# A change to a kernel

A Trainium2 kernel in Tile for eight cores. Each change is traced through the code before it is run; then its result is given, and at the end why.

## The inputs

From the reference program:

~~~python
kernel_name = 'mk_adaln_ffn_d2_seqx_r8_6ee376'
~~~

The reference program's inputs, by name, type and shape, before any split over the cores:

~~~text
x: bfloat16 [32, 128, 128]
fside_BxS_0: bfloat16 [32, 128]
cond_1024: bfloat16 [32, 128]
L0_cond_coeffs: bfloat16 [3, 3, 3]
L0_ffn_Wg: bfloat16 [128, 8]
L0_ffn_bg: bfloat16 [8]
L0_ffn_W1: bfloat16 [8, 128, 256]
L0_ffn_b1: bfloat16 [8, 256]
L0_ffn_W2: bfloat16 [8, 256, 128]
L0_ffn_b2: bfloat16 [8, 128]
L1_cond_Wx: bfloat16 [128, 128]
L1_cond_Wh: bfloat16 [128, 128]
L1_cond_b: bfloat16 [128]
L1_ffn_ln_scale: bfloat16 [128]
L1_ffn_ln_bias: bfloat16 [128]
L1_ffn_gate_w: bfloat16 [8, 128]
L1_ffn_Wg: bfloat16 [8, 128, 256]
L1_ffn_Wu: bfloat16 [8, 128, 256]
L1_ffn_Wd: bfloat16 [8, 256, 128]
L1_ffn_sWg: bfloat16 [128, 256]
L1_ffn_sWu: bfloat16 [128, 256]
L1_ffn_sWd: bfloat16 [256, 128]
~~~

## The kernel

This version passes the check below.

~~~python
import numpy as np
import ml_dtypes
from concourse import mybir
F32 = mybir.dt.float32
BF = mybir.dt.bfloat16
FP16 = mybir.dt.float16
AF = mybir.ActivationFunctionType
OP = mybir.AluOpType
AX = mybir.AxisListType
E = 8
D = 128
NB = 32
W = 2 * NB
SWEEPS = 5
TOL = 2.0 ** -9
POOL_E = (4, 5)
def input_shard_spec():
    b = ("core_a", "core_b", "hbm")
    return {
        "x": (b, None, None),
        "fside_BxS_0": (b, None),
        "cond_1024": (b, None),
    }
def _bc(ap, n):
    return ap.unsqueeze(len(ap.shape)).to_broadcast(list(ap.shape) + [n])
def _top2_gates(nc, pool, pre, lg, inv_t, eps, gt, w):
    v = nc.vector
    t3 = lambda n: pool.tile([128, 2, E], F32, name=pre + n)
    t2 = lambda n: pool.tile([128, 2], F32, name=pre + n)
    z, s2, rd = t2("z"), t2("s2"), t2("rd")
    mx, d, th, sel, den, ex, es = (t3(n) for n in "mx d th sel den ex es".split())
    for r in range(2):
        v.max(out=mx[:, r, :], in_=lg[:, r, :])
    yield
    w.tensor_tensor(d[:], lg, _bc(mx[:, :, 0], E), OP.subtract)
    yield
    v.tensor_tensor(sel[:], lg, _bc(mx[:, :, 1], E), OP.is_ge)
    yield
    nc.scalar.activation(th[:], d[:], AF.Tanh, scale=0.5 * inv_t)
    yield
    v.tensor_scalar(den[:], th[:], -1.0, 1.0, OP.mult, OP.add)
    yield
    v.reciprocal(den[:], den[:])
    w.tensor_scalar(ex[:], th[:], 1.0, None, OP.add)
    yield
    w.tensor_tensor(ex[:], ex[:], den[:], OP.mult)
    yield
    w.tensor_tensor(es[:], ex[:], sel[:], OP.mult)
    yield
    v.tensor_reduce(z[:], ex[:], AX.X, OP.add)
    v.tensor_reduce(s2[:], es[:], AX.X, OP.add)
    yield
    v.scalar_tensor_tensor(rd[:], z[:], float(eps), s2[:], OP.mult, OP.add)
    yield
    v.reciprocal(rd[:], rd[:])
    yield
    w.tensor_tensor(gt, es[:], _bc(rd[:], E), OP.mult)
    yield
def kernel(tc, ins, outs):
    nc = tc.nc
    out = outs[0]
    v, s, pe, g = nc.vector, nc.scalar, nc.tensor, nc.gpsimd
    const_np = np.zeros((128, 152), ml_dtypes.bfloat16)
    const_np[:, :128] = np.eye(128)
    mask_np = np.zeros((128, 12), np.float32)
    for n in range(4):
        for a in range(3):
            for b in range(3):
                r = n * 9 + a * 3 + b
                mask_np[r, 0:4] = (a >= 1, a == 0, a == 2, a != 2)
                mask_np[r, 4:8] = (b >= 1, b == 0, b == 2, b != 2)
                mask_np[r, 8 + n] = 1
    const_np[:, 128:152] = mask_np.view(ml_dtypes.bfloat16)
    const_d = nc.inline_tensor(const_np, "constbf")
    with tc.sbuf_pool(name="const", bufs=1) as cp, tc.sbuf_pool(name="work", bufs=1) as wp, \
            tc.sbuf_pool(name="rot", bufs=3) as rp, tc.psum_pool(name="ps", bufs=1) as pp:
        def bank(i, shape=(128, 512), dt=F32, name="bk"):
            return pp.tile(list(shape), dt, name=name, tag=f"k{i}", bufs=1)
        s.preload_act_table(AF.Gelu)
        f, c = ins["fside_BxS_0"], ins["cond_1024"]
        FC = [cp.tile([36, 128], BF, name=f"FC{i}") for i in range(2)]
        nc.sync.dma_start(out=FC[1][:], in_=c[:, :].unsqueeze(1).to_broadcast([4, 9, 128]))
        CT = cp.tile([128, 152], BF, name="CT")
        nc.scalar.dma_start(out=CT[:], in_=const_d[:])
        nc.sync.dma_start(out=FC[0][:], in_=f[:, :].unsqueeze(1).to_broadcast([4, 9, 128]))
        I = CT[:, 0:128]
        mk = CT[0:36, 128:152].bitcast(F32)
        cf = cp.tile([36, 3], BF, name="cf")
        nc.gpsimd.dma_start(
            out=cf[:], in_=ins["L0_cond_coeffs"][:, :, :].rearrange("a b c -> (a b) c").unsqueeze(0).to_broadcast([4, 9, 3])
        )
        X = [cp.tile([128, 2, D], BF, name=f"X{h}") for h in range(2)]
        xv_ = [ins["x"][2 * h:2 * h + 2, :, :].flatten().rearrange("(p r d) -> p r d", p=128, r=2) for h in range(2)]
        Wx = cp.tile([128, 128], BF, name="Wx")
        Wh = cp.tile([128, 128], BF, name="Wh")
        nc.scalar.dma_start(out=X[0][:], in_=xv_[0])
        nc.scalar.dma_start(out=Wx[:], in_=ins["L1_cond_Wx"][:, :])
        dz = cp.tile([128, 512], BF, name="dz")
        v.memset(dz[:], 0.0)
        bpad = cp.tile([128, 128], BF, name="bpad")
        v.memset(bpad[:], 0.0)
        bgp = cp.tile([128, 2, E], BF, name="bgp")
        v.memset(bgp[:], 0.0)
        nc.gpsimd.dma_start(out=bpad[0:1, :], in_=ins["L1_cond_b"][:].unsqueeze(0))
        nc.gpsimd.dma_start(out=X[1][:], in_=xv_[1])
        W1 = cp.tile([128, E, 256], BF, name="W1")
        W2 = cp.tile([128, E, 2, D], BF, name="W2")
        w1v = ins["L0_ffn_W1"][:, :, :].rearrange("e d h -> d e h")
        w2v = ins["L0_ffn_W2"][:, :, :].rearrange("e (p c) d -> p e c d", c=2)
        b1r = cp.tile([8, 256], BF, name="b1r")
        b2r = cp.tile([8, D], BF, name="b2r")
        nc.sync.dma_start(out=Wh[:], in_=ins["L1_cond_Wh"][:, :])
        nc.sync.dma_start(out=W1[:, 0:4, :], in_=w1v[:, 0:4, :])
        nc.sync.dma_start(out=b1r[:], in_=ins["L0_ffn_b1"][:, :])
        nc.sync.dma_start(out=W2[:, 0:4], in_=w2v[:, 0:4])
        nc.sync.dma_start(out=W1[:, 4:8, :], in_=w1v[:, 4:8, :])
        nc.sync.dma_start(out=W2[:, 4:8], in_=w2v[:, 4:8])
        nc.sync.dma_start(out=b2r[:], in_=ins["L0_ffn_b2"][:, :])
        Wg0 = cp.tile([128, E], BF, name="Wg0")
        nc.gpsimd.dma_start(out=Wg0[:], in_=ins["L0_ffn_Wg"][:, :])
        nc.gpsimd.dma_start(out=bgp[0:1, :, :], in_=ins["L0_ffn_bg"][:].unsqueeze(0).to_broadcast([2, E]).unsqueeze(0))
        hc4 = cp.tile([4, 128], BF, name="hc4")
        nc.gpsimd.dma_start(out=hc4[:], in_=c[:, :])
        gwr = cp.tile([8, 128], BF, name="gwr")
        nc.gpsimd.dma_start(out=gwr[:], in_=ins["L1_ffn_gate_w"][:, :])
        lnr = cp.tile([2, 128], BF, name="lnr")
        nc.gpsimd.dma_start(out=lnr[0:1, :], in_=ins["L1_ffn_ln_scale"][:].unsqueeze(0))
        nc.gpsimd.dma_start(out=lnr[1:2, :], in_=ins["L1_ffn_ln_bias"][:].unsqueeze(0))
        Wg = cp.tile([128, 9, 256], BF, name="Wg")
        Wu = cp.tile([128, 9, 256], BF, name="Wu")
        Wd = cp.tile([128, 9, 2, D], BF, name="Wd")
        nc.gpsimd.dma_start(out=Wg[:, 8, :], in_=ins["L1_ffn_sWg"][:, :])
        nc.gpsimd.dma_start(out=Wu[:, 8, :], in_=ins["L1_ffn_sWu"][:, :])
        nc.gpsimd.dma_start(out=Wd[:, 8], in_=ins["L1_ffn_sWd"][:, :].rearrange("(p c) d -> p c d", c=2))
        nc.gpsimd.dma_start(out=Wg[:, 0:8, :], in_=ins["L1_ffn_Wg"][:, :, :].rearrange("e d h -> d e h"))
        nc.gpsimd.dma_start(out=Wu[:, 0:8, :], in_=ins["L1_ffn_Wu"][:, :, :].rearrange("e d h -> d e h"))
        nc.gpsimd.dma_start(out=Wd[:, 0:8], in_=ins["L1_ffn_Wd"][:, :, :].rearrange("e (p c) d -> p e c d", c=2))
        e0 = cp.tile([128, 128], BF, name="e0")
        v.memset(e0[:], 0.0)
        v.memset(e0[0:1, :], 1.0)
        ones16 = cp.tile([128, 256], BF, name="ones16")
        v.memset(ones16[:], 1.0)
        one1 = cp.tile([128, 1], F32, name="one1")
        v.memset(one1[:], 1.0 / 128)
        mh = cp.tile([128, 2], F32, name="mh")
        g.memset(mh[:], -0.5)
        m128 = cp.tile([128, 128], F32, name="m128")
        g.memset(m128[:], 1.0 / 128)
        F36 = cp.tile([36, 3, 128], BF, name="F36")
        G36 = cp.tile([36, 2, 256], BF, name="G36")
        b1T = cp.tile([128, 2, 8], F32, name="b1T")
        h0T = cp.tile([128, 4], FP16, name="h0T")
        class Half:
            pass
        a, b = Half(), Half()
        for h, z in enumerate((a, b)):
            z.h = h
            z.xT = cp.tile([128, 256], BF, name=f"xT{h}")
            z.dW = cp.tile([128, 256], BF, name=f"dW{h}")
            z.gt0 = cp.tile([128, 2, E], F32, name=f"gtA{h}")
            z.gt1 = cp.tile([128, 2, E], F32, name=f"gtB{h}")
            z.yT = cp.tile([128, 256], BF, name=f"yT{h}")
            z.xp = cp.tile([128, 256], FP16, name=f"xp{h}")
            z.H = cp.tile([128, 256], FP16, name=f"H{h}")
            z.ends = [cp.tile([128, 2, NB + 1], FP16, name=f"end{h}{i}") for i in range(2)]
            z.mine = cp.tile([128, 2, D], BF, name=f"mine{h}")
            z.oes = {}
        y1 = [wp.tile([36, 128], BF, name=f"y1{i}") for i in range(2)]
        y2 = [wp.tile([36, 128], BF, name=f"y2{i}") for i in range(2)]
        def warm(n, k=0):
            wz = bank(k, name="wz")
            for _ in range(n):
                pe.matmul(wz[:], dz[:, 0:128], dz[:], start=True, stop=True)
        def powers():
            s.activation(y1[0][:], FC[0][:], AF.Identity, scale=mk[:, 0:1], bias=mk[:, 1:2])
            s.activation(y2[0][:], FC[0][:], AF.Identity, scale=mk[:, 2:3], bias=mk[:, 3:4])
            v.tensor_scalar(y1[1][:], FC[1][:], mk[:, 4:5], mk[:, 5:6], OP.mult, OP.add)
            v.tensor_scalar(y2[1][:], FC[1][:], mk[:, 6:7], mk[:, 7:8], OP.mult, OP.add)
            gtab(0)
            gtab(1)
            for i in (2, 1, 0):
                v.scalar_tensor_tensor(F36[:, i, :], y1[0][:], cf[:, i:i + 1], y2[0][:], OP.mult, OP.mult)
        def gtab(n):
            gv = G36[:, n // 2].rearrange("p (c n q) -> p n c q", c=2, n=2)[:, n % 2]
            v.scalar_tensor_tensor(gv, y1[1][:].rearrange("p (q c) -> p c q", c=2), mk[:, 8 + n:9 + n],
                                   y2[1][:].rearrange("p (q c) -> p c q", c=2), OP.mult, OP.mult)
        def transp(z):
            wps = bank((1, 4)[z.h], (128, 256), BF, name="wps")
            for r in range(2):
                pe.transpose(wps[:, r * 128:(r + 1) * 128], X[z.h][:, r, :], I)
            s.copy(z.xT[:], wps[:])
        def cond(z):
            h = z.h
            P01 = bank(6, (128, 2, 256), name="P01")
            P2 = bank(5, (128, 256), name="P2")
            for i in (2, 1, 0):
                pe.matmul(P2[:] if i == 2 else P01[:, i, :], F36[:, i, :], G36[:, h, :], start=True, stop=True)
            yield
            ta = wp.tile([128, 256], F32, name=f"ta{h}")
            v.tensor_tensor(ta[:], z.xT[:], P2[:], OP.mult)
            yield
            v.tensor_tensor(ta[:], ta[:], P01[:, 1, :], OP.add)
            yield
            v.tensor_tensor(ta[:], ta[:], z.xT[:], OP.mult)
            yield
            v.tensor_tensor(z.dW[:], ta[:], P01[:, 0, :], OP.add)
            yield
        def router0(z):
            h = z.h
            lp = bank(7, (128, 2, E), name="lp")
            pe.matmul(lp[:].rearrange("p r e -> p (r e)"), e0[:], bgp[:].rearrange("p r e -> p (r e)"), start=True,
                      stop=False, skip_group_check=True)
            for r in range(2):
                pe.matmul(lp[:, r, :], z.dW[:, r * 128:(r + 1) * 128], Wg0[:], start=False, stop=r == 1,
                          skip_group_check=True)
            lg = wp.tile([128, 2, E], F32, name=f"lg{h}")
            v.tensor_copy(lg[:], lp[:])
            yield
            yield from _top2_gates(nc, wp, f"a{h}", lg[:], 1.0 / 5.0, 1e-9, z.gt0[:], v)
            z.gb = wp.tile([128, 2, E], BF, name=f"gb0{h}")
            v.tensor_copy(z.gb[:], z.gt0[:])
            yield
        def gates_t(z):
            gTp = bank(5 if z.h == 0 else 2, (8, 256), name="gTp")
            for r in range(2):
                pe.matmul(gTp[:, r * 128:(r + 1) * 128], z.gb[:, r, :], I, start=True, stop=True)
            z.gT = wp.tile([8, 256], BF, name=f"gT{z.h}")
            v.tensor_copy(z.gT[:], gTp[:])
        def up0(z, e):
            z.u[e] = bank(e % 2, (128, 2, 256), name="u")
            z.hh[e] = rp.tile([128, 2, 256], BF, name="h0", tag="h0")
            for cc in range(2):
                pe.matmul(z.u[e][:, cc, :], W1[:, e, cc::2], z.dW[:], start=True, stop=True)
        def gelu0(z, e, cc):
            s.activation(z.hh[e][:, cc, :], z.u[e][:, cc, :], AF.Gelu, bias=b1T[:, cc, e:e + 1])
        def down0(z, e):
            if e >= 6:
                z.oe[e] = bank(((3, 4), (4, 0))[z.h][e - 6], (128, 2, D), name="oe")
                dst = z.oe[e]
            else:
                if e % 2 == 0:
                    z.oe[e] = bank(((3, 4, 2), (3, 4, 3))[z.h][e // 2], (128, 2, 2, D), name="oe")
                dst = z.oe[e - e % 2][:, e % 2]
            hh = z.hh.pop(e)
            for r in range(2):
                for cc in range(2):
                    pe.matmul(dst[:, r, :], hh[:, cc, r * 128:(r + 1) * 128], W2[:, e, cc, :],
                              start=cc == 0, stop=cc == 1)
        def prod0(z, e):
            n = 1 if e >= 6 else 2
            z.pr[e] = rp.tile([128, n, 2, D], BF, name="pr", tag="pr")
            gv_ = z.gt0[:, :, e:e + n].rearrange("p r e -> p e r")
            src = z.oe.pop(e)[:]
            v.tensor_tensor(z.pr[e][:], src.unsqueeze(1) if n == 1 else src, _bc(gv_, D), OP.mult)
        def accum0(z, e):
            if z.yp is None:
                z.yp = bank(7, (128, 256), name="yp")
            pr = z.pr.pop(e)
            for k in range(1 if e >= 6 else 2):
                for r in range(2):
                    pe.matmul(z.yp[:, r * 128:(r + 1) * 128], pr[:, k, r, :], I, start=e + k + r == 0, stop=False,
                              skip_group_check=True)
        def experts0(z):
            z.yp, z.u, z.hh, z.oe, z.pr = None, {}, {}, {}, {}
            up0(z, 0)
            yield
            prods = ({3: (0,), 4: (2,), 6: (4,)}, {4: (0,), 5: (2,), 6: (4,)})[z.h]
            for e in range(E):
                gelu0(z, e, 0)
                if e + 1 < E:
                    up0(z, e + 1)
                if e == (6, 7)[z.h]:
                    gates_t(z)
                if e == 6:
                    accum0(z, 0)
                if e == 7:
                    down0(z, 6)
                    prod0(z, 6)
                    accum0(z, 2)
                yield
                gelu0(z, e, 1)
                z.u.pop(e)
                if 0 < e < 7:
                    down0(z, e - 1)
                for p in prods.get(e, ()):
                    prod0(z, p)
                if e == 7:
                    down0(z, 7)
                    prod0(z, 7)
                yield
        def tail0(z):
            accum0(z, 4)
            yield
            pe.matmul(z.yp[:], b2r[:], z.gT[:], start=False, stop=False, skip_group_check=True)
            accum0(z, 6)
            yield
            accum0(z, 7)
            yv, pv = classes(z.yT[:]), classes(z.yp[:])
            for ch in range(2):
                v.tensor_copy(yv[:, ch], pv[:, ch])
            z.ps = sweep_bank(z, False, 5 if z.h == 0 else 2)
            yield
            for ch in range(2):
                pe.matmul(z.ps[:, 2 * ch:2 * ch + 2], Wx[:], yv[:, ch], start=False, stop=False, skip_group_check=True)
            yield
            xp = bank(6 if z.h == 0 else 1, (128, 256), name="xp")
            pe.matmul(xp[:], Wx[:], z.xT[:], start=True, stop=False)
            pe.matmul(xp[:], bpad[:], ones16[:], start=False, stop=False)
            pe.matmul(xp[:], Wx[:], z.yT[:], start=False, stop=True)
            v.tensor_scalar(z.xp[:], xp[:], 60000.0, -60000.0, OP.min, OP.max)
            yield
        def classes(ap):
            return ap.rearrange("p (c n q ch) -> p ch c n q", c=2, n=2, ch=2)
        def sweep_bank(z, stop, k):
            ps = bank(k, (128, 8, 2, NB), name="step")
            xv = classes(z.xT[:])
            for ch in range(2):
                pe.matmul(ps[:, 2 * ch:2 * ch + 2], Wx[:], xv[:, ch], start=ch == 0, stop=False, skip_group_check=True)
            pe.matmul(ps[:, 0:4], bpad[:], ones16[:], start=False, stop=stop, skip_group_check=True)
            return ps
        def cls(ap, k):
            return ap.rearrange("p (c n q ch) -> p c ch n q", c=2, n=2, ch=2)[:, k % 2, k // 2]
        def steps(z, ps, prev, last, end, mid=None):
            for k in range(4):
                if prev is not None:
                    pe.matmul(ps[:, k], Wh[:], prev, start=False, stop=True, skip_group_check=True)
                if last:
                    dst = cls(z.H[:], k)
                elif k == 3:
                    dst = end[:, :, 1:1 + NB]
                else:
                    st = rp.tile([128, 2, NB], FP16, name="st", tag=f"st{z.h}")
                    dst = st[:]
                s.activation(dst, ps[:, k], AF.Tanh)
                prev = dst
                if k == 2 and mid:
                    mid()
                yield
        def guess(z):
            yield from steps(z, sweep_bank(z, True, 2 + z.h), None, False, z.ends[1])
        def fill(z, k):
            ps = bank(k, (128, 8, 2, NB), name="step")
            xv = classes(z.xp[:])
            for ch in range(2):
                pe.matmul(ps[:, 2 * ch:2 * ch + 2], I, xv[:, ch], start=ch == 0, stop=False, skip_group_check=True)
            return ps
        def rnn(z):
            def mid():
                z.nps = fill(z, (6, 5)[w % 2])
            for w in range(SWEEPS):
                yield from steps(z, z.ps, z.ends[(w + 1) % 2][:, :, 0:NB], w == SWEEPS - 1, z.ends[w % 2],
                                 mid if w < SWEEPS - 1 else None)
                z.ps = z.nps
        def verify(zs):
            d = wp.tile([128, 2, 2, NB - 1], F32, name="vd")
            for z in zs:
                v.tensor_tensor(d[:, z.h], cls(z.H[:], 3)[:, :, 0:NB - 1], z.ends[SWEEPS % 2][:, :, 1:NB], OP.subtract)
                yield
            cn = wp.tile([128, 1], F32, name="vc")
            v.tensor_reduce(cn[:], d[:].rearrange("p h n q -> p (h n q)"), AX.X, OP.max, apply_absolute_value=True)
            v.tensor_scalar(cn[:], cn[:], TOL, None, OP.is_le)
            yield
            vp = bank(7, (1, 1), name="vp")
            pe.matmul(vp[:], cn[:], m128[:, 0:1], start=True, stop=True)
            bad = wp.tile([1, 1], mybir.dt.int32, name="bad")
            v.tensor_scalar(bad[:], vp[:], 1.0, None, OP.is_lt)
            a.flag = nc.values_load(bad[:], skip_runtime_bounds_check_because="only compared with 0")
            yield
        def redo(zs):
            with tc.If(a.flag != 0):
                for z in zs:
                    st = z.ends[SWEEPS % 2]
                    with tc.For_i(0, NB, 1):
                        ps = fill(z, 7)
                        prev = st[:, :, 0:NB]
                        for k in range(4):
                            pe.matmul(ps[:, k], Wh[:], prev, start=False, stop=True, skip_group_check=True)
                            prev = cls(z.H[:], k)
                            s.activation(prev, ps[:, k], AF.Tanh)
                        v.tensor_copy(st[:, :, 1:1 + NB], prev)
                    drain(router1(z, 7, v))
                    sa = wp.tile([128, 2, D], F32, name=f"fa{z.h}")
                    yb = bank(7, (128, 2, D), name="fy")
                    for r in range(2):
                        pe.matmul(yb[:, r, :], z.yT[:, r * 128:(r + 1) * 128], I, start=True, stop=True)
                    v.tensor_copy(sa[:], yb[:])
                    fg = wp.tile([128, 2, 256], BF, name=f"fg{z.h}")
                    ft = wp.tile([128, 2, 256], BF, name=f"ft{z.h}")
                    for e in range(9 - z.h):
                        gp = bank(7, (128, 2, 256), name="fgp")
                        for cc in range(2):
                            pe.matmul(gp[:, cc, :], Wg[:, e, cc::2], z.H[:], start=True, stop=True)
                        s.activation(fg[:], gp[:], AF.Silu)
                        up = bank(7, (128, 2, 256), name="fup")
                        for cc in range(2):
                            pe.matmul(up[:, cc, :], Wu[:, e, cc::2], z.H[:], start=True, stop=True)
                        v.tensor_tensor(ft[:], fg[:], up[:], OP.mult)
                        po = bank(7, (128, 2, D), name="fo")
                        for r in range(2):
                            for cc in range(2):
                                pe.matmul(po[:, r, :], ft[:, cc, r * 128:(r + 1) * 128], Wd[:, e, cc, :],
                                          start=cc == 0, stop=cc == 1)
                        for r in range(2):
                            if e == 8:
                                v.tensor_tensor(sa[:, r, :], sa[:, r, :], po[:, r, :], OP.add)
                            else:
                                v.scalar_tensor_tensor(sa[:, r, :], po[:, r, :], z.gt1[:, r, e:e + 1], sa[:, r, :],
                                                       OP.mult, OP.add)
                    if z.h == 0:
                        v.tensor_tensor(z.mine[:], sa[:], X[0][:], OP.add)
                        continue
                    hi, lo = fg[:, 0, :], fg[:, 1, :]
                    sv = sa[:].rearrange("p r d -> p (r d)")
                    v.tensor_copy(hi, sv)
                    v.tensor_tensor(lo, sv, hi, OP.subtract)
                    accf = z.acc[:].rearrange("p r d -> p (r d)")
                    pe.matmul(accf, I, hi, start=True, stop=False, skip_group_check=True)
                    pe.matmul(accf, I, lo, start=False, stop=False, skip_group_check=True)
                    v.memset(z.gt1[:], 0.0)
                    for p in z.pend:
                        v.memset(p[:], 0.0)
        def consts1():
            cps = bank(2, name="cps")
            gwp, lnp = cps[:, 0:8], cps[:, 8:10]
            pe.matmul(gwp, gwr[:], I[0:8, 0:8], start=True, stop=True)
            pe.matmul(lnp, lnr[:], I[0:2, 0:2], start=True, stop=True)
            gw = cp.tile([128, 8], F32, name="gw")
            v.tensor_copy(gw[:], gwp)
            ln = cp.tile([128, 2], F32, name="ln")
            v.tensor_copy(ln[:], lnp)
            gs = cp.tile([128, 8], F32, name="gs")
            v.tensor_scalar(gs[:], gw[:], ln[:, 0:1], None, OP.mult)
            lnb = cp.tile([128, 128], F32, name="lnb")
            v.tensor_copy(lnb[:], ln[:, 1:2].to_broadcast([128, 128]))
            yield
            cps = bank(3, name="cps")
            mean_p, cb_p = cps[:, 16:24], cps[:, 24:32]
            pe.matmul(mean_p, m128[:], gs[:], start=True, stop=True)
            pe.matmul(cb_p, lnb[:], gw[:], start=True, stop=True)
            gc = cp.tile([128, 8], F32, name="gc")
            v.tensor_tensor(gc[:], gs[:], mean_p, OP.subtract)
            v.tensor_copy(Rt[:, 0:8], gc[:])
            v.tensor_tensor(Rt[:, 9:17], gc[:], Rt[:, 0:8], OP.subtract)
            v.memset(Rt[:, 8:9], 1.0 / 128)
            v.tensor_copy(cb[:], cb_p)
            yield
        Rt = cp.tile([128, 17], BF, name="Rt")
        cb = cp.tile([128, 8], F32, name="cb")
        def router1(z, k, w):
            h = z.h
            hsq = wp.tile([128, 256], F32, name=f"hsq{h}")
            v.tensor_tensor(hsq[:], z.H[:], z.H[:], OP.mult)
            yield
            rl = bank(k, (128, 2, 10), name="rl")
            for r in range(2):
                cs = slice(r * 128, (r + 1) * 128)
                pe.matmul(rl[:, r, 0:9], z.H[:, cs], Rt[:, 0:9], start=r == 0, stop=False, skip_group_check=True)
                pe.matmul(rl[:, r, 0:8], z.H[:, cs], Rt[:, 9:17], start=False, stop=False, skip_group_check=True)
                pe.matmul(rl[:, r, 9:10], hsq[:, cs], one1[:], start=False, stop=r == 1, skip_group_check=True)
            yield
            rs = wp.tile([128, 2, 10], F32, name=f"rs{h}")
            s.copy(rs[:], rl[:])
            var = wp.tile([128, 2], F32, name=f"var{h}")
            w.tensor_tensor(var[:], rs[:, :, 8], rs[:, :, 8], OP.mult)
            yield
            w.tensor_tensor(var[:], rs[:, :, 9], var[:], OP.subtract)
            yield
            w.tensor_scalar(var[:], var[:], 1e-5, None, OP.add)
            yield
            g.tensor_tensor(var[:], var[:], mh[:], OP.pow)
            yield
            lg = wp.tile([128, 2, E], F32, name=f"lgb{h}")
            w.tensor_tensor(lg[:], rs[:, :, 0:8], _bc(var[:], E), OP.mult)
            yield
            w.tensor_tensor(lg[:], lg[:], cb[:].unsqueeze(1).to_broadcast([128, 2, E]), OP.add)
            yield
            yield from _top2_gates(nc, wp, f"b{h}", lg[:], 1.0, 1e-5, z.gt1[:], g)
        ORDERS = [[8] + list(range(8)), list(range(8)) + [8]]
        def g1(z, i):
            z.gp[i] = bank(((0, 2), (5, 0))[z.h][i % 2], (128, 2, 256), name="gp")
            for cc in range(2):
                pe.matmul(z.gp[i][:, cc, :], Wg[:, ORDERS[z.h][i], cc::2], z.H[:], start=True, stop=True)
        def u1(z, i):
            z.up[i] = bank((1, 3)[(i + z.h) % 2], (128, 2, 256), name="up")
            for cc in range(2):
                pe.matmul(z.up[i][:, cc, :], Wu[:, ORDERS[z.h][i], cc::2], z.H[:], start=True, stop=True)
        def experts1(z, rt):
            nxt = lambda n: [next(rt, None) for _ in range(n)]
            oe, ts, wait, pend = None, {}, [], []
            z.pend = pend
            z.gp, z.up, z.acc = {}, {}, None
            ORDER = ORDERS[z.h]
            n = len(ORDER)
            def acc():
                if z.acc is None:
                    z.acc = bank(7 if z.h == 0 else 6, (128, 2, D), name="acc")
                    for r in range(2):
                        pe.matmul(z.acc[:, r, :], z.yT[:, r * 128:(r + 1) * 128], I, start=r == 0, stop=False,
                                  skip_group_check=True)
                return z.acc
            def accum(last=False):
                p = pend.pop(0)
                accf = acc()[:].rearrange("p r d -> p (r d)")
                for k in range(2):
                    pe.matmul(accf, I, p[:, k].rearrange("p r d -> p (r d)"), start=False, stop=last and k == 1,
                              skip_group_check=True)
            def prods():
                while wait:
                    pe_, po = wait.pop(0)
                    p = rp.tile([128, 2, 2, D], BF, name="pr1", tag="pr")
                    gv_ = z.gt1[:, :, pe_ - 1:pe_ + 1].rearrange("p r e -> p e r")
                    v.tensor_tensor(p[:], po[:], _bc(gv_, D), OP.mult)
                    pend.append(p)
            def down(j):
                nonlocal oe
                e, t = ORDER[j], ts.pop(j)
                if e == 8:
                    for r in range(2):
                        for cc in range(2):
                            pe.matmul(acc()[:, r, :], t[:, cc, r * 128:(r + 1) * 128], Wd[:, e, cc, :],
                                      start=False, stop=j == n - 1 and r + cc == 2, skip_group_check=True)
                    return
                if e % 2 == 0:
                    oe = bank(4 if z.h == 0 else (2, 4)[e // 2 % 2], (128, 2, 2, D), name="oe1")
                for r in range(2):
                    for cc in range(2):
                        pe.matmul(oe[:, e % 2, r, :], t[:, cc, r * 128:(r + 1) * 128], Wd[:, e, cc, :],
                                  start=cc == 0, stop=cc == 1)
                if e % 2 == 1:
                    wait.append((e, oe))
            done = 0
            g1(z, 0)
            yield
            u1(z, 0)
            if z.h:
                acc()
            yield
            for i in range(n):
                e = ORDER[i]
                sg = rp.tile([128, 2, 256], BF, name="sg", tag="sg")
                ts[i] = rp.tile([128, 2, 256], BF, name="t1", tag="t1", bufs=4)
                s.activation(sg[:], z.gp.pop(i)[:], AF.Silu)
                if i + 1 < n:
                    g1(z, i + 1)
                nxt(0 if z.h else 1)
                yield
                if e in POOL_E:
                    us = rp.tile([128, 2, 256], BF, name="us", tag="us")
                    s.copy(us[:], z.up.pop(i)[:])
                    g.tensor_tensor(ts[i][:], sg[:], us[:], OP.mult)
                else:
                    v.tensor_tensor(ts[i][:], sg[:], z.up.pop(i)[:], OP.mult)
                if i + 1 < n:
                    u1(z, i + 1)
                if pend:
                    accum()
                lag = 2 if z.h == 0 or (i and ORDER[i - 1] in POOL_E) else 1
                while done <= i - lag:
                    down(done)
                    done += 1
                nxt(0 if z.h else 20 if i == 4 else 1)
                if i >= 4:
                    prods()
                yield
            if ORDER[-1] == 8:
                prods()
                while pend:
                    accum()
                while done < n:
                    down(done)
                    done += 1
            else:
                while done < n:
                    down(done)
                    done += 1
                prods()
                yield
                while pend:
                    accum(len(pend) == 1)
            v.tensor_tensor(z.mine[:], z.acc[:], X[z.h][:], OP.add)
            yield
        def ship(z):
            h = z.h
            every = cp.tile([128, 8, 256], BF, name=f"every{h}")
            with tc.collective(replica_groups=[list(range(8))], shared_outs=[every[:]], sems=1) as cc_:
                (recv,) = cc_.sems
                cc_.remote_dma_broadcast_einops(every[:], z.mine[:].rearrange("p r d -> p (r d)"), remote_sem=recv,
                                                repeat="R p f -> S p R f")
                cc_.wait_inc(recv, 16, acquire=[every[:]])
            ov = out[:, :, :].rearrange("(R h n) t d -> h R (n t d)", R=8, h=2)[h].rearrange("R (p f) -> p R f", p=128)
            nc.sync.dma_start(out=ov, in_=every[:])
        def step(gen, n=1):
            ok = True
            for _ in range(n):
                ok = next(gen, 0) is None
            return ok
        def drain(*gens):
            gens = list(gens)
            while gens:
                gens = [q for q in gens if step(q)]
        ET = mybir.EngineType
        with tc.manual_schedule(engines={ET.PE, ET.Activation, ET.DVE}):
            warm(8)
            powers()
            transp(a)
            ca, cb_, ga, gb = cond(a), cond(b), guess(a), guess(b)
            step(ca)
            step(ga)
            transp(b)
            step(ca)
            warm(1)
            gtab(2)
            step(ga)
            step(gb)
            step(ca)
            b1p = bank(1, (128, 2, 8), name="b1p")
            for cc in range(2):
                pe.matmul(b1p[:, cc, :], b1r[:, cc::2], I[0:8, 0:8], start=True, stop=True)
            warm(1)
            step(ga)
            step(gb)
            step(ca)
            warm(1)
            drain(ca)
            v.tensor_copy(b1T[:], b1p[:])
            step(ga)
            step(gb)
            warm(1)
            l0a, l0b = experts0(a), experts0(b)
            rt = router0(a)
            step(l0a, 1)
            step(rt, 1)
            step(l0a, 1)
            step(gb)
            gtab(3)
            step(rt, 2)
            h0p = bank(4, (128, 4), name="h0p")
            pe.matmul(h0p[:], hc4[:], I[0:4, 0:4], start=True, stop=True)
            v.tensor_scalar(h0T[:], h0p[:], 60000.0, -60000.0, OP.min, OP.max)
            for z in (a, b):
                for i in range(2):
                    g.tensor_copy(z.ends[i][:, :, 0:1], h0T[:, 2 * z.h:2 * z.h + 2].unsqueeze(2))
            step(l0a, 1)
            step(cb_)
            step(rt, 1)
            step(cb_)
            step(l0a, 1)
            step(rt, 3)
            step(cb_)
            step(rt, 2)
            step(l0a, 1)
            step(cb_)
            drain(rt)
            drain(cb_)
            rtb = router0(b)
            cs = consts1()
            while 7 not in a.u:
                step(l0a)
            step(l0a)
            step(l0b, 1)
            drain(l0a)
            ta, tb = tail0(a), tail0(b)
            ra, rb = rnn(a), rnn(b)
            step(ta)
            step(l0b, 1)
            step(ta, 2)
            step(l0b, 1)
            step(ta)
            step(ra)
            step(l0b, 1)
            step(ta)
            n = 0
            while step(l0b):
                step(ra)
                if n in (0, 1, 2, 3):
                    step(rtb, 4)
                if n == 6:
                    step(cs)
                n += 1
            drain(rtb)
            step(tb)
            step(ra)
            step(tb, 2)
            step(ra)
            step(tb)
            step(rb)
            step(ra)
            step(tb)
            for _ in range(2):
                step(rb)
                warm(1, 4)
                step(ra)
                warm(1, 4)
            step(cs)
            while step(ra):
                warm(1, 4)
                step(rb)
                warm(1, 4)
            ra_, rb_ = router1(a, 7, v), router1(b, 6, g)
            l1a, l1b = experts1(a, ra_), experts1(b, rb_)
            s.preload_act_table(AF.Silu)
            step(rb)
            step(ra_, 1)
            step(l1a, 1)
            warm(1, 4)
            step(ra_, 1)
            step(l1a, 1)
            step(ra_, 4)
            while step(rb):
                step(l1a)
            vf = verify((a, b))
            step(l1a)
            step(vf, 2)
            step(rb_, 2)
            step(l1a)
            step(vf)
            while step(l1a):
                step(rb_)
            drain(vf)
            step(l1b, 2)
            while step(rb_):
                pass
            step(l1b, 2)
            redo((a, b))
            ship(a)
            drain(l1b)
            ship(b)
~~~

## The check

Each version is built for the chip and then run in the instruction-level simulator with its race detector on. The run must end, and the outputs must be finite and agree with the reference within bounds. A version can fail by a data race, a semaphore race, a deadlock, NaN or inf, wrong values, a read of memory that it has not written, or a refusal by the build. The simulator fills memory that was never written with NaN and refuses most reads of bytes that still belong to an earlier tile. Tile gives a tile its slot at its first write; tiles of one tag take their slots in the order in which the code first writes them, while other ready work may be reordered; a deadlock over slots is found when the kernel is built.

## Change 1, to the kernel above

~~~diff
--- before.py
+++ after.py
@@ -13,7 +13,7 @@
 W = 2 * NB
 SWEEPS = 5
 TOL = 2.0 ** -9
-POOL_E = (4, 5)
+POOL_E = ((), (4, 5))
 def input_shard_spec():
     b = ("core_a", "core_b", "hbm")
     return {
@@ -279,6 +279,8 @@
                     accum0(z, 2)
                 yield
                 gelu0(z, e, 1)
+                if e == 7 and z.h:
+                    yield
                 z.u.pop(e)
                 if 0 < e < 7:
                     down0(z, e - 1)
@@ -474,7 +476,7 @@
             yield
             w.tensor_tensor(lg[:], lg[:], cb[:].unsqueeze(1).to_broadcast([128, 2, E]), OP.add)
             yield
-            yield from _top2_gates(nc, wp, f"b{h}", lg[:], 1.0, 1e-5, z.gt1[:], g)
+            yield from _top2_gates(nc, wp, f"b{h}", lg[:], 1.0, 1e-5, z.gt1[:], w)
         ORDERS = [[8] + list(range(8)), list(range(8)) + [8]]
         def g1(z, i):
             z.gp[i] = bank(((0, 2), (5, 0))[z.h][i % 2], (128, 2, 256), name="gp")
@@ -542,9 +544,9 @@
                 s.activation(sg[:], z.gp.pop(i)[:], AF.Silu)
                 if i + 1 < n:
                     g1(z, i + 1)
-                nxt(0 if z.h else 1)
-                yield
-                if e in POOL_E:
+                nxt(2 if 0 < i < 5 and not z.h else 0)
+                yield
+                if e in POOL_E[z.h]:
                     us = rp.tile([128, 2, 256], BF, name="us", tag="us")
                     s.copy(us[:], z.up.pop(i)[:])
                     g.tensor_tensor(ts[i][:], sg[:], us[:], OP.mult)
@@ -554,11 +556,11 @@
                     u1(z, i + 1)
                 if pend:
                     accum()
-                lag = 2 if z.h == 0 or (i and ORDER[i - 1] in POOL_E) else 1
+                lag = 2 if z.h == 0 or (i and ORDER[i - 1] in POOL_E[z.h]) else 1
                 while done <= i - lag:
                     down(done)
                     done += 1
-                nxt(0 if z.h else 20 if i == 4 else 1)
+                nxt(0 if z.h else 20 if i == 4 else 2)
                 if i >= 4:
                     prods()
                 yield
@@ -573,10 +575,12 @@
                 while done < n:
                     down(done)
                     done += 1
+                yield
                 prods()
                 yield
                 while pend:
                     accum(len(pend) == 1)
+                yield
             v.tensor_tensor(z.mine[:], z.acc[:], X[z.h][:], OP.add)
             yield
         def ship(z):
@@ -680,7 +684,9 @@
             drain(rtb)
             step(tb)
             step(ra)
-            step(tb, 2)
+            step(tb)
+            step(ra)
+            step(tb)
             step(ra)
             step(tb)
             step(rb)
@@ -696,7 +702,7 @@
                 warm(1, 4)
                 step(rb)
                 warm(1, 4)
-            ra_, rb_ = router1(a, 7, v), router1(b, 6, g)
+            ra_, rb_ = router1(a, 7, v), router1(b, 6, v)
             l1a, l1b = experts1(a, ra_), experts1(b, rb_)
             s.preload_act_table(AF.Silu)
             step(rb)
@@ -706,20 +712,21 @@
             step(ra_, 1)
             step(l1a, 1)
             step(ra_, 4)
+            n = 2
             while step(rb):
                 step(l1a)
+                n += 1
             vf = verify((a, b))
-            step(l1a)
-            step(vf, 2)
-            step(rb_, 2)
-            step(l1a)
-            step(vf)
+            while n < 19:
+                step(vf)
+                step(rb_)
+                step(l1a)
+                n += 1
             while step(l1a):
-                step(rb_)
-            drain(vf)
-            step(l1b, 2)
-            while step(rb_):
-                pass
+                step(l1b)
+                step(vf)
+                step(rb_, 2)
+            drain(vf, rb_)
             step(l1b, 2)
             redo((a, b))
             ship(a)
~~~

### Trace

1. The diff, in order.
 - `POOL_E` becomes a pair: half a has no Pool experts, half b has 4 and 5.
 - `experts0` has one more yield at `e == 7` for b.
 - Router 1's gates use `w` instead of `g`.
 - In `experts1`, `nxt` counts change, `POOL_E[z.h]` indexes the pair, and two yields join the `else` tail.
 - In the driver, `step(tb, 2)` is split by a `step(ra)`.
 - `router1(b, 6, v)` replaces the Pool form.
 - A counter `n` runs from 2. The `verify`, `router1` and `experts1` steps are re-interleaved (tags k0 to k7), and l1b now starts inside l1a's loop.

2. POOL_E and engines. `e in POOL_E[z.h]` with `()` is always false for a, so a multiplies on DVE: `v.tensor_tensor(ts[i][:], sg[:], z.up.pop(i)[:], OP.mult)`. One operand is in PSUM and one in SBUF, within the single-PSUM-input limit of the Trainium skill's PSUM page. Both uses index the tuple. For `w = v`, the operands are SBUF tiles `rs`, `var`, `lg`, `ex`, all legal on DVE. The power stays on `g`. This closes.

3. Count of l0b and ra. `experts0` yields 1 + 16 = 17 times, and 18 for b now. Four `step(l0b, 1)` precede the loop, so `while step(l0b)` has 14 true trips. `rnn` yields 5 × 4 = 20. ra has 1 step before the loop, reaches 15 after it, and takes 16, 17, 18 among the `step(tb)` lines. The one after `step(rb)` is 19, and the `for _ in range(2)` gives 20 and then the end. `while step(ra)` is false at once. All of a.H is written before `l1a`.

4. Count of rb. It is stepped once among the tb steps, twice in the `for`, never in the `while step(ra)`, and once after the preload: 4. Do a's and b's `fill` banks collide? b's first `mid` is at rb step 3 into bank 6, and a's last use of bank 6 was sweep 3 (ra steps 13 to 16). b's sweep-0 bank 2 is last written at rb step 4, while l1a's first use of bank 2 is `g1(z, 1)` at its third step, after rb step 5. No collision.

5. Loop `while step(rb)`. Steps 5 to 20 are true, 16 trips, each stepping l1a. n goes from 2 to 18. As at least 4 rb steps come earlier on any reading, n cannot exceed 18 here.

6. Steps of l1a. Step 1 is `g1`, step 2 is `u1`, and trip i takes steps 3+2i and 4+2i. For i = 8 these are 19 and 20. `ORDERS[0]` ends in 7, so the `else` branch runs: step 21 the remaining `down`, step 22 `prods()`, step 23 `accum(len(pend) == 1)`, step 24 the add into `z.mine`. There are 24 yields.

7. Life of a's accumulator. `z.acc = bank(7 if z.h == 0 else 6, ...)` is first written where `down(0)` runs with e = 8, at i = 2 under lag 2, in step 8. Its last matmuls are in step 23 and its last read is `v.tensor_tensor(z.mine[:], z.acc[:], X[z.h][:], OP.add)` in step 24. Tag k7 has `bufs=1`, so bank 7 belongs to it from step 8 to step 24.

8. The new verify stepping. `while n < 19` runs once: vf 1 (difference for a), rb_ 1, l1a step 19. Then `while step(l1a)` runs after steps 20 to 24:
 - after step 20: l1b 1, vf 2 (difference for b), rb_ 2 and 3;
 - after step 21: l1b 2, vf 3 (`cn` and its compare), rb_ 4 and 5;
 - after step 22: l1b 3, vf 4, which runs `vp = bank(7, (1, 1), name="vp")` and `pe.matmul(vp[:], cn[:], m128[:, 0:1], start=True, stop=True)`;
 - after step 23 and after 24: further l1b steps, vf already at its end.
 Before the change only three vf steps preceded the loop's end, and `drain(vf)` made vp after the add into `mine`. That ordering is now gone.

9. Can the vp matmul get its slot? It needs the sole k7 slot, which is held by a.acc until every access of a.acc has happened. Those accesses include step 23's `pe.matmul(accf, I, p[:, k]...)`, emitted after vp on the same PE. `pend` is not empty there, since step 22's `prods()` appends the pair of experts 6 and 7. The block is `tc.manual_schedule(engines={ET.PE, ET.Activation, ET.DVE})`, so PE keeps the code's order. PE waits at vp for a release that needs matmuls queued behind it. On DVE too, the `bad` compare reading vp is emitted ahead of the `mine` add. The wait is a cycle.

10. Could another slot or a reorder open it? `tag=f"k{i}", bufs=1` leaves one slot, and vp and acc carry the same tag. No pass over the loop places vf 4 later: with n at most 18 on leaving the rb loop, vf has at least one step before the l1a loop, and so vf 4 comes no later than after step 22. The cycle stands.

11. Remaining places. `router1(b, 6, v)`: `rl` in bank 6 is written at rb_ 2 and read by `s.copy(rs[:], rl[:])` at rb_ 3, both before l1b 2 makes `acc` in bank 6, so that order holds. l1b's `u1(z, 0)` takes bank 3, which a last used at i = 7; `g1(b, 1)` takes bank 0 after a's i = 8 Silu. a's router 1 is finished by the `nxt(20)` at i = 4, ahead of the first `prods()`. These close.

12. Forecast: the l0b, tb and engine changes hold, and the b-half banks hand over in order. The fourth verify step claims bank 7 between a's last `prods()` and its last accumulation, with one slot and fixed PE order, on every schedule. A deadlock over slot k7 is expected, found at build.

Verdict before the run: it deadlocks (chance of passing: 4 in 100).

### Result

The version deadlocked.

~~~text
concourse.bass_interp.DeadlockException: Deadlock detected!
Tile vp_1009 (needed by I-1010, InstMatmult from kernel.py::366) is waiting for a slot of tag 'k7' of pool 'ps' (bufs=1); all of that tag's slots are held by acc_827.
If the tiles on a line above must be live at the same time, raise bufs= for their tag or give some of them another tag.
Core 0, ins I-1012, InstTensorScalarPtr from kernel.py::368 deadlocked waiting for instruction I-1010, InstMatmult from kernel.py::366 to complete in instruction I-1012
Core 0, ins I-1014, InstTensorLoad from kernel.py::369 deadlocked waiting for instruction I-1012, InstTensorScalarPtr from kernel.py::368 to complete in instruction I-1014
Core 0, ins I-1015, InstTensorLoad from kernel.py::369 deadlocked waiting for instruction I-1012, InstTensorScalarPtr from kernel.py::368 to complete in instruction I-1015
Core 0, ins I-1016, InstTensorLoad from kernel.py::369 deadlocked waiting for instruction I-1010, InstMatmult from kernel.py::366 to start in instruction I-1016
Core 0, ins I-1022, InstTensorTensor from kernel.py::475 deadlocked waiting for instruction I-1017, InstTensorLoad from kernel.py::369 to start in instruction I-1022
Core 0, ins I-1023, InstMatmult from kernel.py::507 deadlocked waiting for instruction I-1016, InstTensorLoad from kernel.py::369 to start in instruction I-1023
Core 0, ins I-1024, InstMatmult from kernels/tile_own_b7
~~~

## Trying a fix

Steps 8 and 9 found it: vp_1009 with matmul I-1010 asks for the one k7 slot while acc_827 holds it. The compare I-1012 and later instructions queue behind; the message is cut. Bank 2 is free from l1a step 17 to l1b step 6, so the interleaving can stay.

~~~diff
--- before.py
+++ after.py
@@ -363,5 +363,5 @@
             v.tensor_scalar(cn[:], cn[:], TOL, None, OP.is_le)
             yield
-            vp = bank(7, (1, 1), name="vp")
+            vp = bank(2, (1, 1), name="vp")
             pe.matmul(vp[:], cn[:], m128[:, 0:1], start=True, stop=True)
             bad = wp.tile([1, 1], mybir.dt.int32, name="bad")
~~~

Bank 2's last holder is a's gp of i = 7, read by the Silu of l1a step 17. The next is b's first oe1, in l1b step 6, after the compare that reads vp. Bank 7 then passes from a's acc to redo. The new risk is the flag load ahead of a's last matmuls, and a fault the deadlock hid; the recounted banks 0, 1, 3, 5 and 6 hand over in order, which outweighs both. Chance of passing: 86 in 100.

The patched version passed the check.

The run confirms that the build finishes and the outputs agree once vp leaves bank 7; no chip ran the patched version. The patch cures the fault: bank 2 is empty between half a's last `gp` and half b's first `oe1`, so no order is added and all of change 1's interleaving stays. It gives up nothing of the change, and the printed code shows no other place to mend. The pass does not test the bank counts one by one.

## Why change 1 failed

A single-slot tag can pass to a new tile only after the old tile's last access, so under `tc.manual_schedule` the new tile's first write must not stand ahead of that access on one ordered engine, nor ahead of anything that the access waits for. The rule comes from the code and the message. In the passing kernel the same `vp` line was safe: three verify steps came before l1a ended, and `drain(vf)` followed the add into `z.mine`.

On a chip. The build stops while the instructions are being ordered, so no program exists and nothing reaches a chip.

The trace in hindsight. Step 8 decided it, by counting verify's fourth step to land after l1a step 22, with step 7 giving the accumulator's life to step 24 and step 9 the fixed order on PE and DVE. The counts behind it hold: 14 true l0b trips, 16 rb trips, n at 18, 24 yields of l1a. Steps 9 and 10 hold. The pass of the patched version also fits the bank handovers that steps 4 and 11 read as harmless.

To carry over. When generator steps are re-interleaved under a fixed engine order, count at which step each single-slot bank is claimed and compare it with the step holding the earlier tile's last access, even for lines the change leaves alone.
